# A change to a kernel

A Trainium2 kernel in raw Bass. Each change is traced through the code before it is run; then its result is given, and at the end why.

## The inputs

The reference program's inputs, by name, type and shape:

~~~text
x: float32 [12500, 64]
src: int32 [200000]
dst: int32 [200000]
edge_attr_32: float32 [200000, 32]
edge_weight: float32 [200000]
edge_weight_n2: float32 [200000]
L0_gnn_Wf1: float32 [160, 64]
L0_gnn_bf1: float32 [64]
L0_gnn_Ws1: float32 [160, 64]
L0_gnn_bs1: float32 [64]
L0_gnn_gw1: float32 [64]
L0_gnn_gb1: float32 [64]
L0_gnn_gm1: float32 [64]
L0_gnn_Wf2: float32 [160, 64]
L0_gnn_bf2: float32 [64]
L0_gnn_Ws2: float32 [160, 64]
L0_gnn_bs2: float32 [64]
L0_gnn_gw2: float32 [64]
L0_gnn_gb2: float32 [64]
L0_gnn_gm2: float32 [64]
L1_gnn_W: float32 [64, 64]
L1_gnn_b: float32 [64]
L1_gnn_deg_coeff: float32 [2]
L1_gnn_coeff_param: float32 [3]
L1_gnn_scale_param: float32 [1]
~~~

## The kernel

This version passes the check below. Parts that the changes do not touch are left out, as marked.

~~~python
from contextlib import ExitStack
import numpy as np
import concourse.bass as bass
from concourse import mybir
P = 128
N, E, D, DA = 12500, 200000, 64, 32
TILES = 4
COLS = TILES * P
NT = -(-N // P)
NP = NT * P
GROUPS = 2 * (-(-E // (4 * COLS)))
PAIRS = GROUPS // 2
NB = 4
TRIPS = GROUPS // NB
HALF = GROUPS * COLS
EP = 2 * HALF
SLOTS = 2 * TILES
CH = 7
CHUNKS = NT // CH
# ... lines 20 to 25 stand in the diff
CLASSES = 4
CB = CLASSES * NT
RW = D + 3
WEIGHT_AT, NORM_AT, ROW_AT = D, D + 1, D + 2
PARTS = 4
PART = 2 * P
UNIT = PARTS * PART
NU = 8
UNITS = -(-(EP // PART + NT) // (PARTS * NU)) * NU
# ... lines 35 to 43 left out
CLEARS = EP // P * D // ZI
# ... lines 45 to 48 left out
assert GROUPS % NB == 0 and NT % (2 * CH) == 0 and SEARCH * SEARCH == EP and N > (P - 1) * NT
# ... lines 50 to 55 left out
I32 = mybir.dt.int32
BF16 = mybir.dt.bfloat16
ds = bass.ds
class Steps:
    def __init__(self, engine, sem):
        self.engine, self.sem, self.total, self.k, self.at = engine, sem, 0, 0, 0
    def begin(self, trip=0, per=0):
        self.at, self.k = self.total + trip * per, 0
    def end(self, trips=1, per=None):
        assert per is None or per == self.k, (per, self.k)
        self.total += trips * self.k
        self.at, self.k = self.total, 0
    def then(self, instruction):
        self.need(self.put(instruction))
    def put(self, instruction):
        self.k += 1
        instruction.then_inc(self.sem, 1)
# ... lines 73 to 79 stand in the diff
            return ctx.enter_context(nc.sbuf_tensor(name, shape, dt))
        def psum(name, shape):
            return ctx.enter_context(nc.psum_tensor(name, shape, F32))
        def sem(name):
            return ctx.enter_context(nc.semaphore(name))
        def two(name):
            return [sem(f"{name}_{i}") for i in range(2)]
# ... lines 87 to 90 left out
        inj_d = dram("first_edge_rows", [EP + NP, D])
        sums_d = dram("running_sums", [EP + 1, D])
        ahead_d = dram("rows_gathered_ahead", [PAIRS * P, D])
        same_d = dram("same_dst", [EP], BF16)
# ... lines 95 to 97 left out
        inj_groups = inj_d[0:EP].rearrange("(g p r) f -> g p (r f)", p=P, r=SLOTS)
        sums_groups = sums_d[0:EP].rearrange("(g p r) f -> g p (r f)", p=P, r=SLOTS)
# ... lines 100 to 105 left out
        before = sb("before", [P, P])
        zeros = sb("zeros", [P, ZW])
        node_id_i = sb("node_id_i", [P, NT + 1], I32)
        node_id = sb("node_id", [P, NT + 1])
        drop_i = sb("drop_i", [P, NT], I32)
        drop = sb("drop", [P, NT])
        lane = sb("lane", [P, P])
        part_i = sb("part_i", [P, IDS], I32)
# ... lines 114 to 126 left out
        last_idx = sb("last_idx", [P, NT], I32)
        first_idx = sb("first_idx", [P, NT], I32)
        seam = sb("seam", [P, NT])
        seam_idx = sb("seam_idx", [P, 1], I32)
        weight = sb("weight", [P, GROUPS * SLOTS])
        src_idx = sb("src_idx", [P, GROUPS * SLOTS], I32)
        H = sb("H", [P, NT * D])
        X = sb("X", [P, NT * D])
        stage = sb("stage", [P, 2, CW])
        agg = sb("agg", [P, 2, CW])
        z = agg
        tmp = sb("tmp", [P, CW])
        total = sb("total", [P, CW])
        stat = sb("stat", [P, 8, D])
        small = sb("small", [P, 2, 5, CH])
        seam_get = sb("seam_get", [P, D])
        seam_row = sb("seam_row", [P, D])
        inj = sb("inj", [P, NB, SLOTS * D])
        same = sb("same", [P, NB, COLS], BF16)
        attr = sb("attr", [2 * DA + 1, NB, COLS])
        bucket_at = attr[0:1].rearrange("p b c -> p (b c)")[:, 0:2 * UNITS * PARTS].bitcast(I32).rearrange(
            "p (k n) -> p k n", k=2)
        G = sb("G", [P, NB, SLOTS * D])
        xd_t = sb("xd_t", [P, 2, COLS])
        arena = sb("arena", [P, 16800])
        def carve():
            at = [0]
            def tile(*shape, dt=F32):
                n = int(np.prod(shape))
                view = arena[:, at[0]:at[0] + n]
                at[0] += n
                if dt != F32:
                    view = view.bitcast(dt)
                names = "abc"[:len(shape)]
                sizes = dict(zip(names[1:], shape[1:]))
                return view.rearrange(f"p ({' '.join(names)}) -> p {' '.join(names)}", **sizes) if len(shape) > 1 else view
            return tile
# ... lines 164 to 176 stand in the diff
        gv = tile(2, 2, COLS)
        sum_t = tile(2, COLS)
        sums = tile(2, SLOTS * D)
        x2_t = tile(2, CH * P)[0:D + 1]
        hot = tile(NB, SLOTS * NT // 2).rearrange("p b c -> p (b c)").bitcast(BF16).rearrange("p (b c) -> p b c", b=NB)
        prefix = tile(5, NT)
        base = tile(CLASSES, NT)
# ... lines 184 to 194 left out
        rows = [t.rearrange("p (q c) -> p q c", q=PARTS) for t in (
            *(whole[:].rearrange("p b c -> p (b c)")[:, k * 2 * TILES * RW:(k + 1) * 2 * TILES * RW]
              for whole in (inj, G) for k in range(3)), tile(2 * TILES * RW), tile(2 * TILES * RW))]
        onehot_t = tile(2, SLOTS, P)
        w_msg = tile(2, SLOTS, D)
        prod = tile(SLOTS, D)
        dots = tile(8, SLOTS)
        put_idx = sb("put_idx", [P, NB, SLOTS], I32)
        ps_two = psum("ps_two", [P, 2, COLS])
        ps_inj, ps_g = ps_two[:, 0], ps_two[:, 1]
# ... lines 205 to 210 stand in the diff
        s_search = sem("search_inputs_loaded")
        s_edges = sem("edge_scalars_loaded")
        s_srcs = sem("src_loaded")
        s_weights = sem("weights_loaded")
        s_zeros = sem("zeros_set")
        s_tiles = sem("weight_tiles_zeroed")
        s_pool = sem("pool_constants")
        s_cleared = two("first_edge_rows_cleared")
        s_bclr = sem("bucket_rows_cleared")
        s_zero_row = sem("zero_row_cleared")
        s_same_set = sem("same_set")
        s_same = sem("same_stored")
        s_dve = sem("dve_steps")
        s_act = sem("act_steps")
# ... lines 225 to 234 stand in the diff
        s_stage = sem("stage_ready")
        s_scat = two("node_columns_scattered")
        s_table = two("chunk_stored")
        s_aggd = sem("agg_added")
        s_lasts = sem("last_edges_ready")
        s_agg = two("agg_gathered")
# ... lines 241 to 267 left out
        s_out_st = two("result_stored")
        s_ahead = two("gathered_ahead")
        s_ahead_st = two("ahead_stored")
        s_ahead_in = two("ahead_loaded")
# ... lines 272 to 315 left out
        def done(rnd, h, buf, back=0):
            return h * NB + (rnd * GROUPS + buf + 1 + NB - back)
        def cdone(rnd, h, buf, back=0):
            return h * 2 + (rnd * CHUNKS + buf + 1 + NB - back)
        def scattered(rnd, h):
            return h * (16 * CH) + 16 * CH * (rnd * CP + 1)
        def put_done(engine, rnd, h, buf):
            if rnd or not at_start(h):
                engine.wait_ge(s_scat[buf], scattered(rnd, h) - 16 * CH)
        def tabled(rnd, h, back=0):
            return h * 16 + 16 * (rnd * CP + 2 - back)
        def stored(rnd, h, buf, back=0):
# ... lines 328 to 335 left out
        def udone(h, buf, back=0):
# ... lines 337 to 346 left out
        def chunk(h, buf):
            return ds(h * (2 * CW) + buf * CW, CW)
        def ccols(h, buf):
            return ds(h * (2 * CH) + buf * CH, CH)
        halves = [slice(k * (NT // 2) * D, (k + 1) * (NT // 2) * D) for k in range(2)]
# ... lines 352 to 355 left out
        def across(ap, n):
            return ap.unsqueeze(1).to_broadcast([P, n, ap.shape[1]])
        def along(ap, n):
            return ap.unsqueeze(2).to_broadcast([P, ap.shape[1], n])
        def turned(ap, j):
            return ap.rearrange("p (q j) -> p q j", j=TILES)[:, :, j]
        def pipeline(engine, *stages, steps=None, per=0, n=NB, trips=TRIPS, peel=0):
            def step(i, buf):
                for stage_, lag in stages:
                    h = i + (buf - lag) // n
                    if not isinstance(h, int) or 0 <= h < trips:
                        stage_(h, (buf - lag) % n)
            lags = [lag for _, lag in stages]
            head, tail = max(1, -(-max(lags) // n)) + peel, trips + min(0, *lags) // n
            if steps:
                steps.begin()
            for k in range(n * head):
                step(k // n, k % n)
            if steps:
                steps.end()
            with engine.Fori(head, tail) as i:
                if steps:
                    steps.begin(i - head, per)
                for buf in range(n):
                    step(i, buf)
            if steps:
                steps.end(tail - head, per)
                steps.begin()
            for k in range(n * tail, n * trips + max(lags)):
                step(k // n, k % n)
            if steps:
                steps.end()
        block = ctx.enter_context(nc.Block())
        @block.sync
        def _(sp):
# ... lines 391 to 397 stand in the diff
            load(H[:], nodes(x), s_nodes)
            load(dst_i, dst_e, s_edges)
            load(weight[:], adj_e, s_edges)
            load(deg, deg_e, s_edges)
            load(seam_idx[:], seam_dst.to_broadcast([P, 1]), s_edges)
            load(coef_in[:, 0:2], deg_coeff.to_broadcast([P, 2]), s_edges)
            load(coef_in[:, 2:5], coeff_param.to_broadcast([P, 3]), s_edges)
            load(coef_in[:, 5:6], scale_param.to_broadcast([P, 1]), s_edges)
            with sp.Fori(0, CP) as i:
                for buf in range(2):
                    sp.wait_ge(s_ahead[buf], i * (16 * CH) + 16 * CH)
                    load(ahead_pairs[:, ccols(i, buf)], by_node(agg[:, buf]), s_ahead_st[buf])
            for buf in range(2):
                sp.wait_ge(s_ahead_st[buf], 16 * (CP + 1))
            sp.wait_ge(s_same_set, 1)
            load(same_d.rearrange("(p c) -> p c", p=P), same_all, s_same)
            sp.wait_ge(s_tiles, 1)
            for layer, (Wf, bf, Ws, bs, gw, gb, gm) in enumerate(conv):
                for k, (w, bias) in enumerate(((Wf, bf), (Ws, bs))):
                    for s in range(2):
                        o = slice(s * D, (s + 1) * D)
                        load(w_dst[o, layer, k, o], w[0:D, :], s_weights)
                        load(w_src[o, layer, k, o], w[D:2 * D, :], s_weights)
                        load(w_attr[s * DA:(s + 1) * DA, layer, k, o], w[2 * D:, :], s_weights)
                        load(w_attr[2 * DA:2 * DA + 1, layer, k, o], bias, s_weights)
                for k, v in enumerate((gw, gb, gm)):
                    load(norm_w[:, layer, k, :], v.to_broadcast([P, D]), s_weights)
            load(w_lin[0:D, :], W, s_weights)
            load(w_lin[D:D + 1, :], b, s_weights)
            sp.wait_ge(s_same, 16)
            for layer in range(3):
                for buf in range(2):
                    sp.wait_ge(s_scat[buf], scattered(layer, CP - 1))
                sp.wait_ge(s_sget, 16 * (layer + 1))
                load(inj_d[1:2, :], seam_get[0:1, :], s_sput)
                sp.wait_ge(s_sput, 16 * (layer + 1))
                def load_rows(h, buf):
                    sp.wait_ge(s_injt, done(layer, h, buf, NB))
                    load(inj[:, buf], inj_groups[ds(h * NB + buf, 1)].rearrange("a p c -> p (a c)"), s_load[buf])
                def load_flags(h, buf):
                    sp.wait_ge(s_scan if layer == 2 else s_sumt, done(layer, h, buf, NB))
                    for half in range(2):
                        load(same[half * D:(half + 1) * D, buf],
# ... lines 441 to 457 left out
                if layer == 2:
                    pipeline(sp, (load_rows, -2), (load_flags, -1))
# ... lines 460 to 462 left out
                pipeline(sp, (load_rows, -2), (load_ahead, -2), (load_attr, -1), (load_flags, -1), (store_sums, 4))
                for buf in range(2):
                    sp.wait_ge(s_stored[buf], stored(layer, TRIPS - 1, 2))
                load(seam_row[:], sums_d[EP - 2:EP - 1, :].to_broadcast([P, D]), s_seam)
                table_out = nodes((h_d, wh_d)[layer])
                with sp.Fori(0, CP) as i:
                    for buf in range(2):
                        sp.wait_ge(s_stage, cdone(layer + 1, i, buf))
                        load(table_out[:, chunk(i, buf)], stage[:, buf], s_table[buf])
                if layer == 0:
                    sp.wait_ge(s_hcopy, cdone(0, CP - 1, 1))
                    for at in (PADS_FROM, PADS_FROM + PAD_HALF):
                        load(H[P - 1:P, at:at + PAD_HALF], zeros[0:1, 0:PAD_HALF], s_pads)
            for buf in range(NB):
                sp.wait_ge(s_added[buf], 16 * SLOTS * TRIPS)
            def load_unit(h, buf):
                if not at_start(h):
                    sp.wait_ge(s_wm, udone(h, buf, NU))
                load(rows[buf], bucket_units[ds(h * NU + buf, 1)].rearrange("u p q c -> p (u q) c"), s_unit[buf])
            pipeline(sp, (load_unit, 0), n=NU, trips=UTRIPS)
            with sp.Fori(0, CP) as i:
                for buf in range(2):
                    sp.wait_ge(s_result, cdone(0, i, buf))
                    load(nodes(out)[:, chunk(i, buf)], H[:, chunk(i, buf)], s_out_st[buf])
            for buf in range(2):
                sp.wait_ge(s_out_st[buf], 16 * (CP + 1))
        @block.gpsimd
        def _(pool):
            pool.memset(ident[:], 0.0).then_inc(s_pool, 1)
            pool.memset(before[:], 1.0).then_inc(s_pool, 1)
            pool.wait_ge(s_pool, 2)
            pool.affine_select(out=ident[:], in_=ident[:], compare_op=ALU.not_equal, fill=1.0, base=0,
                               pattern=[[-1, P]], channel_multiplier=1).then_inc(s_pool, 1)
            pool.affine_select(out=before[:], in_=before[:], compare_op=ALU.is_gt, fill=0.0, base=0,
                               pattern=[[-1, P]], channel_multiplier=1).then_inc(s_pool, 1)
            pool.iota(node_id_i[:], pattern=[[1, NT + 1]], base=0, channel_multiplier=NT).then_inc(s_pool, 1)
# ... lines 499 to 504 stand in the diff
            def src_of(g, k):
                return src_idx[:, g * SLOTS + k:g * SLOTS + k + 1]
            def gather(out_, table_in, index, s):
                pool.indirect_dma_start(out_, None, table_in, bass.IndirectOffsetOnAxis(ap=index, axis=0)).then_inc(s, 16)
            def gather_ahead(begin, end):
                for i in range(begin, end):
                    for buf in range(2):
                        wait(s_ahead_st[buf], i * 16 + 16)
                        for c in range(CH):
# ... lines 514 to 547 stand in the diff
                        pool.wait_ge(s_table[buf], tabled(layer - 1, CP - 1))
                else:
                    pool.wait_ge(s_edges, 16 * 7)
                if layer:
                    pool.wait_ge(s_sput, 16 * layer)
                gather(seam_get[:], table_in, seam_idx[:], s_sget)
                def gather_group(g, first=0, to=SLOTS):
                    h, buf = g // NB, g % NB
                    if first == 0:
                        wait(s_gt, done(layer, h, buf, NB))
                    for k in range(first, to):
                        if layer < AHEAD and buf % 2 and k == SLOTS - 1:
                            continue
                        gather(G[:, buf, k * D:(k + 1) * D], table_in, src_of(g, k), s_gath[buf])
                def scatter_group(g):
                    h, buf = g // NB, g % NB
                    wait(s_pidx, done(0, h, buf))
                    wait(s_norm, done(0, h, buf))
                    wait(s_put, done(0, h, buf))
# ... lines 567 to 579 left out
                for buf in range(2):
                    pool.wait_ge(s_stored[buf], stored(layer, TRIPS - 1, 2))
                for k in range(CHUNKS):
                    wait(s_aggd, cdone(layer, k // 2, k % 2, 2))
                    for c in range(CH):
                        gather(agg[:, k % 2, c * D:(c + 1) * D], sums_d, last_idx[:, k * CH + c:k * CH + c + 1],
# ... lines 586 to 592 stand in the diff
                pe.wait_ge(s_scan, done(layer, h, buf, 1))
                for j in range(TILES):
                    mm = pe.transpose(turned(ps_inj, j), inj[:, buf, j * P:(j + 1) * P], ident[:])
                mm.then_inc(s_injt, 1)
            for layer in range(2):
                def turn_rows(h, buf):
# ... lines 599 to 603 left out
                    for j in range(TILES):
                        mm = pe.transpose(turned(ps_g, j), G[:, buf, j * P:(j + 1) * P], ident[:])
                    mm.then_inc(s_gt, 1)
                def products(h, buf):
                    pe.wait_ge(s_sumt, done(layer, h, buf, 2))
                    pe.wait_ge(s_attr[buf], loaded(16, layer, h))
                    for k in range(2):
                        pe.matmul(ps_gv[:, buf % 2, k], w_attr[:, layer, k], attr[:, buf], start=True, stop=False)
                    pe.wait_ge(s_xs, done(layer, h, buf))
                    for k in range(2):
                        pe.matmul(ps_gv[:, buf % 2, k], w_src[:, layer, k], xs_t[:, buf % 2], start=False, stop=False)
                    pe.wait_ge(s_scan, done(layer, h, buf))
                    for k in range(2):
                        mm = pe.matmul(ps_gv[:, buf % 2, k], w_dst[:, layer, k], xd_t[:, buf % 2], start=False, stop=True)
                    mm.then_inc(s_gates, 1)
                def turn_sums(h, buf):
                    pe.wait_ge(s_sumt, done(layer, h, buf))
                    pe.wait_ge(s_sums, done(layer, h, buf, 1))
                    for j in range(TILES):
                        mm = pe.transpose(ps_out[:, j * P:(j + 1) * P], turned(sum_t[:, buf % 2], j), ident[:])
                    mm.then_inc(s_turned, 1)
                def count(h, buf):
                    pe.wait_ge(s_hot, done(0, h, buf))
                    for k in range(2):
                        mm = pe.matmul(ps_pos[:, 0:CB], ones_b[:], hot[:, buf, k * CB:(k + 1) * CB],
                                       start=at_start(h) and buf + k == 0,
                                       stop=isinstance(h, int) and (h, buf, k) == (TRIPS - 1, NB - 1, 1))
                    mm.then_inc(s_counted, 1)
                pipeline(pe, (turn_rows, 0), (products, 1), (turn_sums, 3), *([(count, 2)] if layer == 0 else []))
                pe.wait_ge(s_part, 2 * layer + 1)
                pe.matmul(ps_out[:, 0:CW], ones[:], total[:], start=True, stop=True).then_inc(s_tot, 1)
                pe.wait_ge(s_part, 2 * layer + 2)
                pe.matmul(ps_out[:, 0:D], ones[:], stat[:, 2], start=True, stop=True).then_inc(s_tot, 1)
            with pe.Fori(0, CP) as i:
                for buf in range(2):
                    pe.wait_ge(s_z, cdone(0, i, buf))
                    pe.wait_ge(s_ztc, cdone(0, i, buf, 1))
                    pe.sem_inc(s_petick, 1)
                    for c in range(CH):
                        mm = pe.transpose(ps_gv[0:D, 0, c // TILES, c % TILES * P:(c % TILES + 1) * P],
                                          z[:, buf, c * D:(c + 1) * D], ident[:])
                    mm.then_inc(s_zt, 1)
                    pe.wait_ge(s_ztc, cdone(0, i, buf))
                    pe.wait_ge(s_whc, cdone(0, i, buf, 1))
                    for c in range(CH):
                        mm = pe.matmul(ps_out[:, c * D:(c + 1) * D], x2_t[:, buf, c * P:(c + 1) * P], w_lin[:],
                                       start=True, stop=True)
                    mm.then_inc(s_wh, 1)
            pe.wait_ge(s_prefix, 1)
            pe.wait_ge(s_stage, cdone(2, CP - 1, 1))
            pe.wait_ge(s_whc, cdone(0, CP - 1, 1))
            for c in range(IDS):
                to = (ps_out, ps_pos)[c // TILES]
                mm = pe.transpose(to[:, c % TILES * P:(c % TILES + 1) * P], part_bucket[:, c:c + 1].to_broadcast([P, P]),
                                  ident[:])
            mm.then_inc(s_bxs, 1)
            def turn_first(h, buf):
                turn_inj(2, h, buf)
            def count_group(h, buf):
                pe.wait_ge(s_hot, done(1, h, buf))
                pe.wait_ge(s_reached, done(0, h, buf, 1))
                for k in range(2):
                    mm = pe.matmul(ps_counts[buf % 2][:, 0:CB], ones_b[:], hot[:, buf, k * CB:(k + 1) * CB],
                                   start=k == 0, stop=k == 1)
                mm.then_inc(s_counted, 1)
            def turn_back(h, buf):
                pe.wait_ge(s_scan, done(2, h, buf))
                pe.wait_ge(s_sq, done(0, h, buf, 1))
                for j in range(TILES):
                    mm = pe.transpose(ps_g[:, j * P:(j + 1) * P], turned(xd_t[:, buf % 2], j), ident[:])
                mm.then_inc(s_wt, 1)
            def rank(h, buf):
# ... lines 676 to 678 left out
                for k in range(2):
                    pe.wait_ge(s_ranked[k], done(0, h, buf, 2))
                    to = ps_ranks[buf % 2][k][:, 0:CB]
# ... lines 682 to 689 left out
            def turn_marks(h, buf):
                pe.wait_ge(s_onehot, udone(h, buf))
                pe.wait_ge(s_atc, udone(h, buf, 2))
                for k in range(SLOTS):
                    mm = pe.transpose(turned_ps[:, buf % 2, k], onehot[:, buf % NB, k], ident[:])
                mm.then_inc(s_att, 1)
            buckets = []
            wh_flat = wh_rows.rearrange("p t f -> p (t f)")
            def pick(h, buf):
# ... lines 699 to 707 left out
                for k in range(SLOTS):
                    col = k % TILES * (D + 1)
                    mm = pe.matmul(ps_two[:, k // TILES, col:col + D + 1], onehot_t[:, buf % 2, k],
                                   wh_flat[:, ds(buckets[PARTS * (buf % 2) + k // 2], D + 1)], start=True, stop=True)
                mm.then_inc(s_wr, 1)
            def sum_unit(h, buf):
                pe.wait_ge(s_wm, udone(h, buf))
                pe.wait_ge(s_hadd, udone(h, buf, 2))
                for k in range(SLOTS):
                    mm = pe.matmul(summed[buf % 2][:, k // 2], onehot[:, buf % NB, k], w_msg[:, buf % 2, k],
                                   start=k % 2 == 0, stop=k % 2 == 1)
                mm.then_inc(s_outs, 1)
# ... lines 720 to 723 left out
        def _(act):
# ... lines 725 to 736 left out
            act.dma_start(sums_d[EP:EP + 1, :], zeros[0:1, 0:D]).then_inc(s_zero_row, 16)
            def wait(s, value):
                act.wait_ge(s, value)
                act.sem_inc(s_atick, 1)
# ... lines 741 to 748 left out
            for layer in range(2):
                def copy_rows(h, buf):
                    act.wait_ge(s_gt, done(layer, h, buf))
                    act.wait_ge(s_gates, done(layer, h, buf, 2))
                    nc.scalar.copy(xs_t[:, buf % 2], ps_g).then_inc(s_xs, 1)
# ... lines 754 to 762 left out
                def copy_sums(h, buf):
                    act.wait_ge(s_turned, done(layer, h, buf))
                    act.wait_ge(s_stored[buf % 2], stored(layer, h, buf, 1))
                    nc.scalar.copy(sums[:, buf % 2], ps_out[:]).then_inc(s_sums, 1)
                def clear_part(k):
                    act.dma_start(bucket_parts[:, ds(k * ZB, ZB)], zeros[:, 0:ZB]).then_inc(s_bclr, 16)
# ... lines 769 to 780 left out
                if layer == 0:
                    with act.Fori(0, CP) as i:
                        for buf in range(2):
                            wait(s_stage, cdone(1, i, buf))
                            nc.scalar.copy(H[:, chunk(i, buf)], stage[:, buf]).then_inc(s_hcopy, 1)
                    continue
                with act.Fori(0, CP) as i:
                    for buf in range(2):
                        act.wait_ge(s_lnv, cdone(0, i, buf))
                        nc.scalar.activation(small[:, buf, 2], small[:, buf, 2], ACT.Sqrt).then_inc(s_lnr, 1)
                        wait(s_z, cdone(0, i, buf))
                        nc.scalar.copy(H[:, chunk(i, buf)], z[:, buf]).then_inc(s_hcopy, 1)
                        act.wait_ge(s_zt, cdone(0, i, buf))
                        act.wait_ge(s_wh, cdone(0, i, buf, 2))
# ... lines 795 to 797 left out
                        act.wait_ge(s_wh, cdone(0, i, buf))
                        put_done(act, 2, i, buf)
                        act.wait_ge(s_table[buf], tabled(1, i, 1))
                        nc.scalar.copy(stage[:, buf], ps_out[:, 0:CW]).then_inc(s_stage, 1)
                        nc.scalar.copy(wh_rows[:, ccols(i, buf), 0:D], by_node(ps_out[:, 0:CW])).then_inc(s_whc, 1)
            def fill_put(h, buf):
# ... lines 804 to 808 left out
                nc.scalar.activation(sq[:, buf % 2], ps_g, ACT.Square).then_inc(s_sq, 1)
# ... lines 810 to 813 left out
            nc.scalar.activation(by_node(X[:]), wh_rows[:, :, 0:D], ACT.Square).then_inc(s_whsq, 1)
            def make_marks(h, buf):
                act.wait_ge(s_unit[buf], h * 16 + 16)
                act.wait_ge(s_outs, udone(h, buf, NB))
                row_now = rows[buf].rearrange("p q (j f) -> p (q j) f", f=RW)[:, :, ROW_AT]
# ... lines 819 to 823 left out
            def copy_marks(h, buf):
                act.wait_ge(s_att, udone(h, buf))
                act.wait_ge(s_wr, udone(h, buf, 2))
                nc.scalar.copy(onehot_t[:, buf % 2].rearrange("p k e -> p (k e)"),
                               ps_gv[:, buf % 2].rearrange("p k c -> p (k c)")).then_inc(s_atc, 1)
# ... lines 829 to 834 left out
            steps.end()
            copy_marks(0, 0)
            pipeline(act, (copy_marks, -1), (roots, 0), (make_marks, -3), steps=steps, per=NU, n=NU, trips=UTRIPS)
            def square_centred(h, buf):
                act.wait_ge(s_mid, cdone(0, h, buf))
                act.wait_ge(s_lnv, cdone(1, h, buf, 2))
                nc.scalar.activation(agg[:, buf], H[:, chunk(h, buf)], ACT.Square).then_inc(s_midsq, 1)
            def final_roots(h, buf):
                act.wait_ge(s_lnv, cdone(1, h, buf))
                nc.scalar.activation(small[:, buf, 2], small[:, buf, 2], ACT.Sqrt).then_inc(s_lnr, 1)
            pipeline(act, (square_centred, 0), (final_roots, 1), n=2, trips=CP)
        @block.vector
        def _(dve):
# ... lines 848 to 851 left out
            for s in by_two:
                dve.sem_inc(s, NB)
            for pair in by_sp:
                for s in pair:
                    dve.sem_inc(s, 16)
            for t in (w_dst, w_src):
                v.memset(t[:], 0.0)
            v.memset(w_attr[:], 0.0).then_inc(s_tiles, 1)
# ... lines 860 to 895 stand in the diff
                    (first, now), (first, ds(h * (2 * CH) + buf * CH + 1, CH)), (valid, now), (row, now),
                    (first_idx, now)))
                then(v.tensor_tensor(ok, e, f, ALU.is_gt))
                then(v.scalar_tensor_tensor(ok, node_id[:, now], float(N), ok, ALU.is_lt, ALU.mult))
                then(v.tensor_scalar(r, f, float(HALF), float(EP - 1), ALU.is_ge, ALU.mult))
                then(v.scalar_tensor_tensor(r, f, 2.0, r, ALU.mult, ALU.subtract))
# ... lines 902 to 918 stand in the diff
            then(v.tensor_scalar(row, e, float(HALF), float(EP - 1), ALU.is_gt, ALU.mult))
            then(v.scalar_tensor_tensor(row, e, 2.0, row, ALU.mult, ALU.subtract))
            then(v.scalar_tensor_tensor(row, row, float(EP + 2), valid, ALU.subtract, ALU.mult))
            then(v.tensor_scalar(last_idx[:], row, float(EP), None, ALU.add))
            dve.sem_inc(s_lasts, 1)
            then(v.tensor_scalar(seam[:], f, float(HALF), None, ALU.is_lt))
            then(v.scalar_tensor_tensor(seam[:], e, float(HALF), seam[:], ALU.is_gt, ALU.mult))
            dve.wait_ge(s_edges, 16 * 7)
# ... lines 927 to 929 left out
            then(v.tensor_reduce(coef[:, 4:5], coef_in[:, 2:5], AX.X, ALU.max))
            then(v.tensor_scalar(coef[:, 0:3], coef_in[:, 2:5], coef[:, 4:5], None, ALU.subtract))
            v.scalar_tensor_tensor(coef[:, 3:4], coef_in[:, 5:6], -1.0, coef_in[:, 5:6], ALU.mult,
                                   ALU.min).then_inc(s_deg, 1)
            steps.end()
# ... lines 935 to 941 left out
            then(v.tensor_reduce(coef[:, 6:7], coef[:, 0:3], AX.X, ALU.add))
# ... lines 943 to 945 left out
            then(v.tensor_tensor(coef[:, 11:12], coef[:, 8:9], coef[:, 9:10], ALU.subtract))
# ... lines 947 to 950 left out
            then(v.tensor_scalar(deg_tmp, deg_tmp, MAGIC, None, ALU.subtract))
            then(v.scalar_tensor_tensor(bucket[:], deg_tmp, -float(NT), deg, ALU.mult, ALU.add))
            then(v.tensor_scalar(row_of[:], deg_tmp, -1.0, None, ALU.mult))
            dve.sem_inc(s_setup, 1)
            steps.end()
# ... lines 956 to 965 left out
            def layer_norm(t, rnd, h, buf):
# ... lines 967 to 973 left out
                dve.wait_ge(s_lnr, cdone(rnd, h, buf))
                then(v.reciprocal(m[:, 4], m[:, 2]))
                return v.tensor_tensor(t, by_node(t), along(m[:, 4], D), ALU.mult)
            def mark_buckets(rnd, h, buf):
# ... lines 978 to 981 left out
                at = ds(h * (NB * SLOTS) + buf * SLOTS, SLOTS)
                ids = bucket[:, at]
# ... lines 984 to 987 left out
            def start_buckets():
# ... lines 989 to 1000 left out
                for c in range(IDS):
                    then(v.tensor_scalar(junk_, ends, part_id[:, c:c + 1], 0.0, ALU.is_le, ALU.add,
                                         accum_out=part_bucket[:, c:c + 1]))
# ... lines 1004 to 1007 left out
                dve.sem_inc(s_prefix, 1)
            for layer in range(2):
# ... lines 1010 to 1015 left out
                def fold(h, buf):
                    dve.wait_ge(s_gates, done(layer, h, buf))
                    v.tensor_scalar(gv[:, buf % 2, 0], ps_gv[:, buf % 2, 0], GATE_MIN, None, ALU.max).then_inc(s_fold, 1)
# ... lines 1019 to 1032 left out
                def add_sums(h, buf):
# ... lines 1034 to 1036 left out
                    dve.wait_ge(s_agg[buf], h * (16 * CH) + 16 * CH * (layer * CP + 1))
                    v.tensor_tensor(hc, hc, agg[:, buf], ALU.add).then_inc(s_aggd, 1)
                    dve.wait_ge(s_aggd, cdone(layer, h, buf))
# ... lines 1040 to 1053 left out
                dve.sem_inc(s_part, 1)
# ... lines 1055 to 1074 left out
                with dve.Fori(0, CP) as i:
                    steps.begin(i, 4 if layer == 0 else 20)
                    for buf in range(2):
# ... lines 1078 to 1080 left out
                        if layer == 0:
                            dve.wait_ge(s_table[buf], tabled(0, i, 1))
                            dve.wait_ge(s_hcopy, cdone(0, i, buf, 2))
                            put_done(dve, 1, i, buf)
                            v.scalar_tensor_tensor(stage[:, buf], tmp[:], SLOPE, tmp[:], ALU.mult,
                                                   ALU.max).then_inc(s_stage, 1)
                            dve.wait_ge(s_stage, cdone(1, i, buf))
                            continue
                        dve.wait_ge(s_zt, cdone(0, i, buf, 2))
                        dve.wait_ge(s_hcopy, cdone(1, i, buf, 2))
# ... lines 1091 to 1101 left out
            v.tensor_copy(reached[:, 0], base.rearrange("p c t -> p (c t)")).then_inc(s_reached, 1)
# ... lines 1103 to 1112 left out
            def place_group(h, buf):
# ... lines 1114 to 1123 left out
                v.tensor_reduce(put[:, buf, :, NORM_AT], by_node(sq[:, buf % 2]), AX.X, ALU.add).then_inc(s_norm, 1)
            pipeline(dve, (mark_group, 0), (carry_group, 1), (add_counts, 1), (place_group, 2), steps=steps, per=2 * NB)
            dve.wait_ge(s_whc, cdone(0, CP - 1, 1))
# ... lines 1127 to 1130 left out
            v.tensor_reduce(wh_rows[:, :, D], by_node(X[:]), AX.X, ALU.add).then_inc(s_whn, 1)
# ... lines 1132 to 1196 left out
            steps.end()
            def centre(h, buf):
                t, m = H[:, chunk(h, buf)], small[:, buf]
                then(v.tensor_reduce(m[:, 0], by_node(t), AX.X, ALU.add))
                then(v.tensor_scalar(m[:, 1], m[:, 0], -1.0 / D, None, ALU.mult))
                v.tensor_tensor(t, by_node(t), along(m[:, 1], D), ALU.add).then_inc(s_mid, 1)
            def spread(h, buf):
                m = small[:, buf]
                dve.wait_ge(s_midsq, cdone(0, h, buf))
                dve.wait_ge(s_result, cdone(0, h, buf, 2))
                then(v.tensor_reduce(m[:, 3], by_node(agg[:, buf]), AX.X, ALU.add))
                v.tensor_scalar(m[:, 2], m[:, 3], 1.0 / D, EPS, ALU.mult, ALU.add).then_inc(s_lnv, 1)
            def divide(h, buf):
                t, m = H[:, chunk(h, buf)], small[:, buf]
                dve.wait_ge(s_lnr, cdone(1, h, buf))
                dve.wait_ge(s_mid, cdone(0, h, buf))
                then(v.reciprocal(m[:, 4], m[:, 2]))
                v.tensor_tensor(t, by_node(t), along(m[:, 4], D), ALU.mult).then_inc(s_result, 1)
            pipeline(dve, (centre, 0), (divide, 2), (spread, 1), steps=steps, per=8, n=2, trips=CP)
_OUT = (N, D)
def kernel(**inputs):
# ... lines 1218 to 1220 left out
    def edges(w, fill):
        padded = np.full((EP,) + w.shape[1:], fill, w.dtype)
        padded[:E] = w
        return padded
    def by_slot(w):
        return np.ascontiguousarray(w.reshape(2, GROUPS, P, TILES).transpose(2, 1, 3, 0).reshape(P, -1))
    x = np.zeros((NP, D), a["x"].dtype)
    x[:N] = a["x"]
    src, dst = edges(a["src"], 0), edges(a["dst"], N)
    dst_prev = np.concatenate([np.full(1, -1, dst.dtype), dst[:-1]])
    dst_prev[HALF] = -1
# ... lines 1232 to 1239 stand in the diff
    }
    for layer in (1, 2):
        for name in ("Wf", "bf", "Ws", "bs", "gw", "gb", "gm"):
            w = a[f"L0_gnn_{name}{layer}"]
            arrays[f"{name}{layer}"] = w if w.ndim == 2 else w.reshape(1, -1)
    arrays["W"] = a["L1_gnn_W"]
    for name in ("b", "deg_coeff", "coeff_param", "scale_param"):
        arrays[name] = a[f"L1_gnn_{name}"].reshape(1, -1)
    arrays = {k: np.ascontiguousarray(w) for k, w in arrays.items()}
    nc = bacc.Bacc("TRN2", target_bir_lowering=False, num_devices=1)
    ap = {k: nc.dram_tensor(f"in_{k}", w.shape, mybir.dt.from_np(w.dtype), kind="ExternalInput").ap()
# ... lines 1251 to 1257 stand in the diff
    return result.results[0]["out"][:N]
~~~

## The check

Each version is built for the chip and then run in the instruction-level simulator with its race detector on. The run must end, and the outputs must be finite and agree with the reference within bounds. A version can fail by a data race, a semaphore race, a deadlock, NaN or inf, wrong values, a read of memory that it has not written, or a refusal by the build. The simulator fills memory that was never written with NaN and refuses most reads of bytes that still belong to an earlier tile. The race detector takes semaphore waits and drains, with what follows from them, as order. Queue order serves between TensorE's matmuls and transposes, except in the row-tile case below; on another engine it does not order a compute instruction's write after an earlier compute instruction's read, whatever the distance. It also counts as data races, when nothing orders them, two engines on one PSUM bank and 32-partition quadrant, reads included; two matmuls from different row tiles of one tiling mode into one bank and quadrant; and two Pool instructions in which different Q7 cores both read or both write the same 16 partitions, the cores being counted from each operand's start partition. A wait on an engine's compute instruction covers its earlier compute instructions. Most reads of SBUF or PSUM bytes last written under another tensor's name are refused, padding included.

## Change 1, to the kernel above

~~~diff
--- before.py
+++ after.py
@@ -20,6 +20,8 @@
 CP = CHUNKS // 2
 CW = CH * D
 SEARCH = 448
+SEARCH_TILES = 4
+SP = SEARCH // SEARCH_TILES
 AHEAD = 1
 PADS_FROM = (N - (P - 1) * NT) * D
 PAD_HALF = (NT * D - PADS_FROM) // 2
@@ -73,7 +75,7 @@
         return self.k
     def need(self, k):
         self.engine.wait_ge(self.sem, self.at + k)
-def gnn(nc, x, dst_rows, dst_blocks, dst_prev, block_last, seam_dst, src_g, dst_e, adj_e, deg_e,
+def gnn(nc, x, dst_rows, dst_blocks, dst_prev, seam_dst, src_g, dst_e, adj_e, deg_e,
         attr_t, conv, W, b, deg_coeff, coeff_param, scale_param, out):
     with ExitStack() as ctx:
         def sb(name, shape, dt=F32):
@@ -164,13 +166,21 @@
         tile = carve()
         dst_now, dst_was, dst_i = (tile(GROUPS * SLOTS, dt=I32) for _ in range(3))
         deg, deg_tmp = tile(GROUPS * SLOTS), tile(GROUPS * SLOTS)
-        last_i, last_f, junk = tile(SEARCH, dt=I32), tile(SEARCH), tile(SEARCH)
-        block_rows = tile(2, CH, SEARCH, dt=I32)
+        junk = tile(SEARCH)
+        below = tile(2, SEARCH_TILES, CH * P)
+        blocks = below[:, 1].rearrange("p k n -> p (k n)").bitcast(I32).rearrange("p (a k c) -> p a k c", a=2, c=SEARCH)
+        below_end = stage[:].rearrange("p b c -> p (b c)")[:, 0:SEARCH_TILES * P].rearrange("p (k n) -> p k n", n=P)
+        rises = G[:].rearrange("p b c -> p (b c)")[:, 0:SEARCH_TILES * (SEARCH + 1)].rearrange(
+            "p (k c) -> p k c", c=SEARCH + 1)
+        ids_i, ids = (inj[:].rearrange("p b c -> p (b c)")[:, k * CH * P:(k + 1) * CH * P] for k in range(2))
+        ids_i = ids_i.bitcast(I32)
+        bounds = tmp[:, 0:SEARCH_TILES * (CHUNKS + 1)]
+        bound_0 = total[:, 0:SEARCH_TILES]
+        bound = total[:, SEARCH_TILES:3 * SEARCH_TILES].rearrange("p (b k) -> p b k", b=2)
         search = tile(2, 3, CH)
         first, valid, row = tile(NT + 1), tile(NT), tile(NT)
         same_all = tile(EP // P // 2, dt=BF16)
         lane_i = tile(P, dt=I32)
-        block_idx = sb("block_idx", [P, 2, CH], I32)
         tile = carve()
         squares = tile(NT * D)
         xs_t = tile(2, COLS)
@@ -205,6 +215,7 @@
         ps_pos = psum("ps_pos", [P, COLS])
         ps_gv = psum("ps_gv", [P, 2, 2, COLS])
         ps_out = psum("ps_out", [P, COLS])
+        found = (*(ps_gv[:, a, k] for a in range(2) for k in range(2)), ps_inj, ps_g, ps_pos)
         ps_ranks = ((ps_pos, ps_out), (ps_gv[:, 1, 0], ps_gv[:, 1, 1]))
         ps_counts = (ps_gv[:, 0, 0], ps_gv[:, 0, 1])
         s_nodes = sem("x_loaded")
@@ -225,10 +236,12 @@
         s_ptick = sem("pool_waited")
         s_atick = sem("act_waited")
         s_petick = sem("pe_waited")
-        s_bidx = sem("block_idx_ready")
-        s_rows = two("block_rows_gathered")
-        s_end_idx = sem("end_block_idx_ready")
-        s_end_rows = sem("end_block_gathered")
+        s_bidx = sem("block_steps_ready")
+        s_blocks = sem("dst_blocks_loaded")
+        s_found = sem("block_rows_found")
+        s_read = sem("block_rows_read")
+        s_end_idx = sem("end_steps_ready")
+        s_end_rows = sem("end_block_found")
         s_deg = sem("deg_ready")
         s_dega = sem("deg_activated")
         s_setup = sem("setup_done")
@@ -391,7 +404,10 @@
             def load(out_, in_, s):
                 sp.dma_start(out_, in_).then_inc(s, 16)
             load(src_idx[:], src_g, s_srcs)
-            load(last_i, block_last.to_broadcast([P, SEARCH]), s_search)
+            by_tile = "(k p) c -> p k c"
+            load(blocks[0:SP, 0], dst_blocks.rearrange(by_tile, p=SP), s_blocks)
+            load(blocks[1:SP, 1, 0], dst_blocks[0:SP - 1], s_blocks)
+            load(blocks[0:SP, 1, 1:SEARCH_TILES], dst_blocks[SP - 1:SEARCH - 1].rearrange(by_tile, p=SP), s_blocks)
             load(dst_now, dst_rows, s_search)
             load(dst_was, dst_prev, s_search)
             load(X[:], nodes(x), s_nodes)
@@ -499,6 +515,7 @@
             pool.iota(drop_i[:], pattern=[[P, NT]], base=EP, channel_multiplier=1).then_inc(s_pool, 1)
             pool.iota(lane_i, pattern=[[1, P]], base=0, channel_multiplier=0).then_inc(s_pool, 1)
             pool.iota(part_i[:], pattern=[[P, IDS]], base=0, channel_multiplier=1).then_inc(s_pool, 1)
+            pool.iota(ids_i, pattern=[[1, CH], [NT, P]], base=0, channel_multiplier=0).then_inc(s_pool, 1)
             def wait(s, value):
                 pool.wait_ge(s, value)
                 pool.sem_inc(s_ptick, 1)
@@ -514,34 +531,22 @@
                             pair = (i * 2 + buf) * CH + c
                             gather(agg[:, buf, c * D:(c + 1) * D], x, src_of(2 * pair + 1, SLOTS - 1), s_ahead[buf])
             pool.wait_ge(s_srcs, 16)
-            pool.wait_ge(s_end_idx, 1)
-            gather(block_rows[:, 1, 0], dst_blocks, block_idx[:, 1, 0:1], s_end_rows)
-            gather_ahead(0, CP // 2)
-            def find_column(h, buf, c):
-                if c == 0:
-                    wait(s_bidx, cdone(0, h, buf))
-                gather(block_rows[:, buf, c], dst_blocks, block_idx[:, buf, c:c + 1], s_rows[buf])
+            gather_ahead(0, CP)
             def put_column(layer, h, buf, c):
                 if c == 0:
                     wait(s_stage, cdone(layer, h, buf))
                 if layer == 0 and buf == 0 and c == 0 and at_start(h):
-                    gather_ahead(CP // 2, CP)
                     for half in range(2):
                         pool.wait_ge(s_cleared[half], 8 * CLEARS)
                 col = (2 * h + buf) * CH + c
+                rows_now = stage[:, buf, c * D:(c + 1) * D] if layer else X[:, col * D:(col + 1) * D]
                 pool.indirect_dma_start(
                     inj_d, bass.IndirectOffsetOnAxis(ap=first_idx[:, col:col + 1], axis=0),
-                    stage[:, buf, c * D:(c + 1) * D], None).then_inc(s_scat[buf], 16)
+                    rows_now, None).then_inc(s_scat[buf], 16)
             for layer in range(3):
-                stages = []
-                for c in range(CH):
-                    if layer == 0:
-                        stages.append((lambda h, buf, c=c: find_column(h, buf, c), 0))
-                    stages.append((lambda h, buf, c=c: put_column(layer, h, buf, c), 0 if layer else 3))
-                for k in range(CHUNKS + stages[-1][1]):
-                    for stage_, lag in stages:
-                        if 0 <= k - lag < CHUNKS:
-                            stage_((k - lag) // 2, (k - lag) % 2)
+                for k in range(CHUNKS):
+                    for c in range(CH):
+                        put_column(layer, k // 2, k % 2, c)
                 table_in = (x, h_d, wh_d)[layer]
                 if layer:
                     for buf in range(2):
@@ -586,7 +591,21 @@
                                s_agg[k % 2])
         @block.tensor
         def _(pe):
-            pe.wait_ge(s_pool, 8)
+            pe.wait_ge(s_end_idx, 1)
+            for k in range(SEARCH_TILES):
+                mm = pe.matmul(ps_out[:, 0:SEARCH + 1], below_end[0:SP, k], rises[0:SP, k], start=k == 0,
+                               stop=k == SEARCH_TILES - 1)
+            mm.then_inc(s_end_rows, 1)
+            def find_rows(h, buf):
+                pe.wait_ge(s_bidx, cdone(0, h, buf))
+                for c in range(CH):
+                    pe.wait_ge(s_read, h * (2 * CH) + (buf * CH + c + 1))
+                    for k in range(SEARCH_TILES):
+                        mm = pe.matmul(found[c][:, 0:SEARCH + 1], below[0:SP, buf, k, c * P:(c + 1) * P], rises[0:SP, k],
+                                       start=k == 0, stop=k == SEARCH_TILES - 1)
+                    mm.then_inc(s_found, 1)
+            pipeline(pe, (find_rows, 0), n=2, trips=CP)
+            pe.wait_ge(s_pool, 9)
             pe.wait_ge(s_weights, 16 * (2 * 19 + 2))
             def turn_inj(layer, h, buf):
                 pe.wait_ge(s_load[buf], loaded(16, layer, h))
@@ -860,36 +879,53 @@
             v.memset(ones[:], 1.0)
             v.memset(attr[2 * DA:2 * DA + 1], 1.0)
             v.memset(ones_b[:], 1.0)
+            v.memset(blocks[0:1, 1, 0].bitcast(F32), 0.0)
+            dve.sem_inc(s_read, CH)
+            def find_end_steps():
+                for k in range(SEARCH_TILES):
+                    at = CHUNKS * SEARCH_TILES + k
+                    step = v.tensor_scalar(below_end[0:SP, k], ids[0:SP, 0:P], bounds[0:SP, at:at + 1], None, ALU.is_gt)
+                step.then_inc(s_end_idx, 1)
             steps.begin()
             then(v.memset(xd_t[:, 1, COLS - 1:COLS], 0.0))
-            dve.wait_ge(s_search, 48)
+            then(v.memset(rises[:, :, SEARCH], 1.0))
+            then(v.memset(rises[0:1, 0, SEARCH:SEARCH + 1], 0.0))
+            dve.wait_ge(s_blocks, 48)
+            v.tensor_tensor(rises[0:SP, :, 0:SEARCH], blocks[0:SP, 0], blocks[0:SP, 1], ALU.subtract)
+            then(v.tensor_copy(bound_0[0:SP], blocks[0:SP, 1, :, SEARCH - 1]))
+            then(v.memset(bound_0[0:1, 0:1], -1.0))
+            for i in range(CHUNKS + 1):
+                shifted = v.tensor_scalar(bounds[0:SP, i * SEARCH_TILES:(i + 1) * SEARCH_TILES], bound_0[0:SP],
+                                          -float(CH * i), None, ALU.add)
+            then(shifted)
+            dve.wait_ge(s_pool, 9)
+            then(v.tensor_copy(ids, ids_i))
+            find_end_steps()
+            dve.wait_ge(s_search, 32)
             v.tensor_tensor(same_all, dst_now, dst_was, ALU.is_equal).then_inc(s_same_set, 1)
-            then(v.tensor_copy(last_f, last_i))
-            dve.wait_ge(s_pool, 8)
             then(v.tensor_copy(node_id[:], node_id_i[:]))
             then(v.tensor_copy(drop[:], drop_i[:]))
             then(v.tensor_copy(lane[:], lane_i))
             then(v.tensor_copy(part_id[:], part_i[:]))
             then(v.tensor_tensor(upto[:], ones[:], before[:], ALU.subtract))
             steps.end()
-            def find_blocks(at, buf, n):
-                then(v.tensor_scalar(search[:, buf, 0, 0:n], node_id[:, at], 0.0, None, ALU.add))
-                for c in range(n):
-                    then(v.tensor_scalar(junk, last_f, search[:, buf, 0, c:c + 1], 0.0, ALU.is_lt, ALU.add,
-                                         accum_out=search[:, buf, 1, c:c + 1]))
-                then(v.tensor_scalar(search[:, buf, 2, 0:n], search[:, buf, 1, 0:n], float(SEARCH - 1), None, ALU.min))
-                return v.tensor_scalar(block_idx[:, buf, 0:n], search[:, buf, 2, 0:n], 0.0, None, ALU.add)
-            def find_edges(at, buf, n):
-                for c in range(n):
-                    then(v.tensor_scalar(junk, block_rows[:, buf, c], search[:, buf, 0, c:c + 1], 0.0, ALU.is_lt,
-                                         ALU.add, accum_out=search[:, buf, 1, c:c + 1]))
-                then(v.scalar_tensor_tensor(first[:, at], search[:, buf, 2, 0:n], float(SEARCH),
-                                            search[:, buf, 1, 0:n], ALU.mult, ALU.add))
             def find_block(h, buf):
-                find_blocks(ccols(h, buf), buf, CH).then_inc(s_bidx, 1)
+                then(v.tensor_scalar(search[:, buf, 0], node_id[:, ccols(h, buf)], 0.0, None, ALU.add))
+                then(v.tensor_scalar(bound[:, buf], bounds[:, ds(h * (2 * SEARCH_TILES) + buf * SEARCH_TILES,
+                                                                SEARCH_TILES)], 0.0, None, ALU.add))
+                for k in range(SEARCH_TILES):
+                    step = v.tensor_scalar(below[0:SP, buf, k], ids[0:SP], bound[0:SP, buf, k:k + 1], None, ALU.is_gt)
+                step.then_inc(s_bidx, 1)
+            def find_edge_in(rows, to, buf, c):
+                then(v.tensor_scalar(junk, rows[:, 0:SEARCH], search[:, buf, 0, c:c + 1], 0.0, ALU.is_lt, ALU.add,
+                                     accum_out=search[:, buf, 1, c:c + 1]))
+                then(v.scalar_tensor_tensor(to, rows[:, SEARCH:SEARCH + 1], float(SEARCH), search[:, buf, 1, c:c + 1],
+                                            ALU.mult, ALU.add))
             def find_edge(h, buf):
-                dve.wait_ge(s_rows[buf], h * (16 * CH) + 16 * CH)
-                find_edges(ccols(h, buf), buf, CH)
+                for c in range(CH):
+                    dve.wait_ge(s_found, h * (2 * CH) + (buf * CH + c + 1))
+                    find_edge_in(found[c], first[:, ds(h * (2 * CH) + (buf * CH + c), 1)], buf, c)
+                    dve.sem_inc(s_read, 1)
             def stage_x(h, buf):
                 now = ccols(h, buf)
                 f, e, ok, r, idx_now = (w[:, at] for w, at in (
@@ -902,17 +938,13 @@
                 then(v.tensor_tensor(r, r, drop[:, now], ALU.subtract))
                 then(v.tensor_tensor(r, r, ok, ALU.mult))
                 then(v.tensor_tensor(r, r, drop[:, now], ALU.add))
-                then(v.tensor_scalar(idx_now, r, 0.0, None, ALU.add))
-                put_done(dve, 0, h, buf)
-                v.tensor_scalar(stage[:, buf], X[:, chunk(h, buf)], 1.0, None, ALU.mult).then_inc(s_stage, 1)
+                v.tensor_scalar(idx_now, r, 0.0, None, ALU.add).then_inc(s_stage, 1)
             steps.begin()
-            end = slice(NT, NT + 1)
-            find_blocks(end, 1, 1).then_inc(s_end_idx, 1)
-            dve.wait_ge(s_end_rows, 16)
-            find_edges(end, 1, 1)
+            then(v.tensor_copy(search[:, 1, 0, 0:1], node_id[:, NT:NT + 1]))
+            dve.wait_ge(s_end_rows, 1)
+            find_edge_in(ps_out, first[:, NT:NT + 1], 1, 0)
             steps.end()
-            dve.wait_ge(s_nodes, 32)
-            pipeline(dve, (find_block, 0), (find_edge, 1), (stage_x, 2), steps=steps, per=2 * (CH + 2 + CH + 1 + 8),
+            pipeline(dve, (find_block, 0), (find_edge, 1), (stage_x, 2), steps=steps, per=2 * (2 + 2 * CH + 7),
                      n=2, trips=CP, peel=1)
             steps.begin()
             f, e = first[:, 0:NT], first[:, 1:NT + 1]
@@ -1232,8 +1264,7 @@
     attr = edges(a["edge_attr_32"], 0).reshape(2, GROUPS, COLS, DA).transpose(1, 0, 3, 2)
     arrays = {
         "x": x, "dst_rows": dst.reshape(P, EP // P), "dst_blocks": dst.reshape(SEARCH, SEARCH),
-        "dst_prev": dst_prev.reshape(P, EP // P), "block_last": dst.reshape(SEARCH, SEARCH)[:, -1].reshape(1, SEARCH),
-        "seam_dst": dst[HALF:HALF + 1].reshape(1, 1), "src_g": by_slot(src),
+        "dst_prev": dst_prev.reshape(P, EP // P), "seam_dst": dst[HALF:HALF + 1].reshape(1, 1), "src_g": by_slot(src),
         "dst_e": by_slot(dst),
         "adj_e": by_slot(edges(a["edge_weight"], 0)), "deg_e": by_slot(edges(a["edge_weight_n2"], 0)),
         "attr_t": attr.reshape(GROUPS, 2 * DA, COLS),
@@ -1251,7 +1282,7 @@
           for k, w in arrays.items()}
     out = nc.dram_tensor("out", [NP, D], F32, kind="ExternalOutput").ap()
     conv = [[ap[f"{name}{layer}"] for name in ("Wf", "bf", "Ws", "bs", "gw", "gb", "gm")] for layer in (1, 2)]
-    gnn(nc, ap["x"], ap["dst_rows"], ap["dst_blocks"], ap["dst_prev"], ap["block_last"], ap["seam_dst"],
+    gnn(nc, ap["x"], ap["dst_rows"], ap["dst_blocks"], ap["dst_prev"], ap["seam_dst"],
         ap["src_g"], ap["dst_e"], ap["adj_e"], ap["deg_e"], ap["attr_t"], conv, ap["W"], ap["b"],
         ap["deg_coeff"], ap["coeff_param"], ap["scale_param"], out)
     result = run_bass_kernel_spmd(nc, [{f"in_{k}": w for k, w in arrays.items()}], core_ids=[0])
~~~

### Trace

1. Hunks in order.
 - Constants: SEARCH_TILES=4, SP=112.
 - `gnn` loses `block_last`.
 - Arena: `last_i`, `last_f` and `block_rows` go. `below` [2,4,896] comes, with `blocks` as an I32 view of `below[:, 1]`. `below_end` lies in stage, `rises` in G, `ids_i`/`ids` in inj, `bounds` in tmp, `bound_0`/`bound` in total. `block_idx` is removed.
 - PSUM: `found` names seven banks.
 - Semaphores: s_rows is replaced by s_blocks, s_found and s_read.
 - SP: three block loads replace `last_i`.
 - Pool: a ninth constant (iota to `ids_i`); block gathers removed; `gather_ahead(0, CP)` comes first; layer 0 scatters straight from X.
 - PE: matmuls find the block rows.
 - DVE: step masks, reads from PSUM, no copy of X to stage, no s_nodes wait.
 - Host: the `block_last` array goes.

2. Arena size: the old tiles were 448+448+448+2·7·448 = 7616 words. The new ones are 448+2·4·896 = 7616. Later carve offsets are unchanged. `rises` needs 4·449 = 1796 of G's 2048, `ids` ends at 1792 of inj's 2048, `below_end` takes 512 of 896, and `bounds` takes 60 of 448. All fit.

3. Loads of blocks. `blocks[0:SP, 0]` gets row k·112+p. `blocks[1:SP, 1, 0]` gets rows 0..110, so partition p holds row p-1. `dst_blocks[111:447]` is 336 = 3·112 rows, so tile k≥1 holds row 112k+p-1. Partition 0 of tile 0 is set by `v.memset(blocks[0:1, 1, 0].bitcast(F32), 0.0)`. Is that memset visible to the subtract? `then(v.memset(xd_t...))` waits on a later DVE instruction, which covers it. The three DMAs are covered by `wait_ge(s_blocks, 48)`.

4. Arithmetic. Row j contributes `below·(block[j]-block[j-1])` where the last of block j-1 is under the id. Since dst is sorted, the sum telescopes to block b, with b = min(count, 447). Column 448 counts ones except at row 0, giving b. `bound_0[0,0] = -1` always selects row 0. `ids` = c+98p is compared with bound-7i; node id is 7i+c+98p, so they agree. The end uses i=14, bound-98 against 98p, matching node_id column 98. All values are integers up to 12500, and partial sums stay far below 2^24. The values come out right.

5. Order inside the setup. `bound_0` is copied with `then`, then set to -1 with `then`. The fifteen `shifted` writes are covered by `then(shifted)`. `ids` is copied after s_pool 9: two memsets, two selects and five iotas (node, drop, lane, part, ids) make nine. `find_end_steps` signals s_end_idx from its last mask, and `rises` precedes it on DVE under completed waits. Uninitialised bytes? PE reads only 0:SP of `rises` and `below`, all written under G, stage and arena.

6. Matmul legality: K=112, M=128, 449 output columns = 1796 bytes, which is within one 2 KiB bank. Each group has `start=k == 0`. DVE's `find_edge_in` has one PSUM tensor input per instruction; in the second operation the other input is in SBUF. Both rules hold as the Trainium skill's PSUM page states them.

7. Handshakes, first trips. s_read is primed with 7. For chunk 0, PE waits 1..7. For chunk 1, c=0 it waits 8, which is DVE's first read. For the last chunk (13, c=6), it waits 98, which is 7+91 reads, i.e. through chunk 12, c=6. DVE waits s_found 7·13+7 = 98 at the end. s_bidx keeps the earlier `cdone(0,h,buf)` form. Can it lock? DVE does find_block(1) and then find_edge(0); PE needs only s_bidx of chunk 0. No cycle.

8. Does find_block(k) overwrite `below[buf]` while PE reads chunk k-2? At step k-1 DVE ran find_edge(k-2), which waited for all seven of its s_found increments. Closed. find_block(0,1) overwrites `blocks`: its last readers were the subtract and the copy, completed under `then`. Closed too.

9. Step count: find_block 2, find_edge 14, stage_x 7 (is_gt, is_lt, two for r, two with drop, one with ok). This gives 23 per chunk, matching `2 * (2 + 2 * CH + 7)`.

10. Reuse of G, inj and stage. The G gathers follow all layer-0 `put_column` calls on Pool, the last of which waits for s_stage of chunk 13. DVE gave that after s_found 98, so PE has finished with `rises`. inj loads follow s_scat of all scatters, hence after the `ids` reads. Stage is written next by layer-0 normalization, long after s_end_rows. PSUM banks of `found`: turn_inj waits on s_load, which follows those scatters. No overlap.

11. Removed waits. Old stage_x read X after `dve.wait_ge(s_nodes, 32)`, and Pool scattered stage after s_stage. Now `rows_now = ... X[:, col * D:(col + 1) * D]` is read by the Pool indirect DMA. X is written by SP's `load(X[:], nodes(x), s_nodes)`. Who waits for it?
 - Pool before the first scatter: s_pool, `s_srcs, 16`, s_ahead_st in gather_ahead, s_stage, s_cleared. None is s_nodes.
 - s_stage comes from DVE, whose printed waits are s_blocks, s_pool, s_search 32, s_end_rows and s_found; the s_nodes wait is deleted.
 - PE before find_rows waits only s_end_idx, s_bidx and s_read.
 - s_srcs and s_search belong to other loads.

12. Could s_ahead_st close it? It signals SP stores issued after the X load, and SP itself never waits on s_nodes before issuing them. The Trainium skill's DMA page says completion is not FIFO per issuing engine and that the completion semaphore is the ordering an author has. Its strongly ordered increment might cover equal 16-engine transfers. The s_cleared increments come from clears issued elsewhere; part of ACT's start (725–736) is left out, and those clears concern inj_d, not X.

13. At trip 0, `put_column(0, 0, 0, 0)` reads X columns 0..63; at the last trip it reads columns 97·64 onward. Neither has a completed wait on `s_nodes`, the semaphore of X's load. H, loaded on the same semaphore, may have lost its cover as well; its first DVE reader's lines are left out.

14. Ranking: the X read by Pool's scatter has no wait on `s_nodes`, the semaphore of SP's load, in the printed lines. The 2-D iota pattern into a flat view is a smaller build uncertainty. Search values, handshakes and buffer reuse hold. The forecast is a data race on X, first met at the layer-0 scatter.

Verdict before the run: it fails with a data race (chance of passing: 13 in 100).

### Result

The version read memory that it had not written, or went out of bounds.

~~~text
RuntimeError: Attempt to read data for sbuf tensor tmp (id: 39) accessed memory that's partially uninitialized
~~~

## Trying a fix

The message names a read of `tmp` that is partly uninitialised. `bounds` is `tmp[:, 0:60]`, and its fifteen writes `bounds[0:SP, ...]` fill all 60 columns on partitions 0 to 111 only. `find_block` copies `bounds[:, ds(...)]` into `bound[:, buf]` on all 128, so partitions 112 to 127 of the source were never written. The change's copy line is the fault. The masks read only `bound[0:SP, ...]`, so the repair limits the copy to `0:SP`; filling the other rows would supply values that nobody uses. The other printed reads of the new views stay within written rows. The separate fault of step 11, forecast and not reported, is guarded against too: Pool's first scatter from X needs the completed X load, so it waits for `s_nodes` to reach 32.

~~~diff
--- before.py
+++ after.py
@@ -537,4 +537,5 @@
                     wait(s_stage, cdone(layer, h, buf))
                 if layer == 0 and buf == 0 and c == 0 and at_start(h):
+                    pool.wait_ge(s_nodes, 32)
                     for half in range(2):
                         pool.wait_ge(s_cleared[half], 8 * CLEARS)
@@ -912,5 +913,5 @@
             def find_block(h, buf):
                 then(v.tensor_scalar(search[:, buf, 0], node_id[:, ccols(h, buf)], 0.0, None, ALU.add))
-                then(v.tensor_scalar(bound[:, buf], bounds[:, ds(h * (2 * SEARCH_TILES) + buf * SEARCH_TILES,
+                then(v.tensor_scalar(bound[0:SP, buf], bounds[0:SP, ds(h * (2 * SEARCH_TILES) + buf * SEARCH_TILES,
                                                                 SEARCH_TILES)], 0.0, None, ALU.add))
                 for k in range(SEARCH_TILES):
~~~

The copy now reads exactly the 112 written rows, and its consumers read the same rows; no step count changes. The new wait orders the X load, and the H load with it, before every layer-0 scatter and what follows from them. SP issues both loads before any of its waits, so no cycle arises. The remaining risk is a fault in the left-out lines, such as an early user of `tmp`, `total` or a reused PSUM bank. Chance of passing: 80 in 100.

The patched version failed with a data race.

~~~text
RaceCondition: Single-core race (core 0)
WRITE(arena) without proper synchronization with prior op READ(arena) which is DVE instruction #435, but this WRITE is only synchronized with DVE instructions through #434.
Prior Instruction I-23246 : DVE TensorScalarPtr wait:S[dve_steps]>=337 out=[dt.int32@first_idx_set+91:[[98, 128], [1, 7]]] in=[dt.float32@arena_set+15786:[[16800, 128], [1, 7]], 0] op0=AluOpType.add reverse0=False op1=AluOpType.bypass reverse1=False apply_transpose=False is_tensor_scalar_addr=False is_scalar_tensor_tensor=False is_tensor_tensor_scan=False negate_second_output=False  update:S[stage_ready]++1
[cut]
~~~

### A second try, on top of the first

The first try's faults no longer show; a race that the early stop had hidden does. DVE instruction #435, the last chunk's index conversion, reads `arena` from word 15786 and writes `first_idx` from column 91. The arena tiles before `row` total 15695 words, so 15786 is `row[:, 91:98]`. The change turned that conversion from a `then` into one that signals only `s_stage`, and no `s_dve` wait covers it. The next printed DVE write is `then(v.tensor_scalar(row, e, ...))` over all of `row`, with DVE covered only through #434; the message is cut before it names the write. The repair has to order that write after #435. A DVE wait for `s_stage` at `cdone(0, CP - 1, 1)`, which is 18, does so once and leaves the 23 steps per chunk as they are.

~~~diff
--- before.py
+++ after.py
@@ -950,4 +950,5 @@
             steps.begin()
             f, e = first[:, 0:NT], first[:, 1:NT + 1]
+            dve.wait_ge(s_stage, cdone(0, CP - 1, 1))
             then(v.tensor_scalar(row, e, float(HALF), float(EP - 1), ALU.is_gt, ALU.mult))
             then(v.scalar_tensor_tensor(row, e, 2.0, row, ALU.mult, ALU.subtract))
~~~

The wait is met by DVE's own fourteenth chunk increment on top of the initial four, so it cannot lock, and it covers #435 and every earlier conversion before `row` is overwritten. Later `s_stage` increments come from engines ordered after this wait, so the semaphore stays clean. Within the pipeline each chunk uses its own columns of `row`. What can still fail is a later reuse of `tmp`, `total` or PSUM in left-out lines. Chance of passing: 82 in 100.

The patched version passed the check.

The run confirms that both reported faults are gone; the patched version was not run on a chip. Both repairs cure their faults and drop no part of the change. "The separate fault of step 11" was never reported, so the need for the `s_nodes` wait is unproven. "The initial four" rests partly on left-out lines. The `row` write needs some earlier DVE wait that covers the final conversion; a wait on `s_dve` would serve only if that conversion, or an instruction after it, had raised `s_dve`.

## Why change 1 failed

The rule that decides the first fault is the check's: most reads of memory that the kernel has not written, a compute copy's among them, are refused, whether or not the value is used. Before the change the search read `last_i` and gathered block rows, and no view of `tmp` took part.

For this fault only the checker objects. The Trainium skill's VectorE page describes each partition as an independent lane with no cross-lane path, so the spare partitions of `bound` cannot reach the masks in the others.

The second fault has its own rule: on an engine other than TensorE, queue order does not order a compute instruction's write after an earlier compute instruction's read. The old index conversion stood inside a `then`, which made DVE wait for it.

The trace in hindsight. Step 5 went wrong. It asked about uninitialised bytes and answered "PE reads only 0:SP of `rises` and `below`", leaving DVE's own reads of the new scratch unchecked. Step 2 had checked only the width of `bounds` ("60 of 448"), not its partitions.

Steps 11 to 14 forecast a race on X. The failing version's run stopped at the read of `tmp`, and both tries carried the `s_nodes` wait, so no run shown tested the X load without it. That race is not confirmed.

Step 9 counted the seven `then` calls but missed that the `idx_now` write had lost its own. A correct step count says nothing of an instruction that has left the count. The run of the first try reported this race. Step 14's claim that buffer reuse holds was therefore false as well: the reuse of `row` after the last conversion was not ordered.

To carry over. When a change fills scratch tiles on fewer than 128 partitions, compare the partition range of every write with that of every later read on every engine, including small copies whose extra partitions nobody uses. When an instruction's own wait is replaced by a signal to another engine, check the next write on the same engine to what it read.
